# Fewer early shared-expert tiles, transposed routed tiles moved into the gates buffer, and gate-weighted output biases of the late shared tiles issued in batches of 32-row products

A Trainium2 kernel in raw Bass, reviewed for correctness before it was run.

## The reference

~~~python
import numpy as np
import jax
import jax.numpy as jnp
def _softmax(x, axis=-1):
    return jax.nn.softmax(x, axis=axis)
def _gelu(x):
    return jax.nn.gelu(x, approximate=True)
def _silu(x):
    return jax.nn.silu(x)
def _sigmoid(x):
    return jax.nn.sigmoid(x)
def _layernorm(x, axis=-1, eps=1e-05):
    m = jnp.mean(x, axis=axis, keepdims=True)
    v = jnp.var(x, axis=axis, keepdims=True)
    return (x - m) / jnp.sqrt(v + eps)
def _scatter_add(tgt, idx, src, axis=0):
    return tgt.at[idx].add(src)
def _segment_sum(src, seg, n):
    return jax.ops.segment_sum(src, seg, n)
kernel_name = 'mk_xattn_ffn_d1_seqx_r4_4ace4d'
def setup_inputs(seed: int=0):
    np.random.seed(seed)
    _w = jnp.asarray
    def _rec_inputs():
        import jax
        import jax.numpy as jnp
        _rk = jax.random.key(seed)
        x = -0.0003929 + 0.9999 * jax.random.normal(jax.random.fold_in(_rk, 1), (32, 100, 256), jnp.float32)
        _lenS = 100 - jax.random.randint(jax.random.fold_in(_rk, 7), (32,), 0, max(1, 100 // 4) + 1, jnp.int32)
        _lenS2 = 361 - jax.random.randint(jax.random.fold_in(_rk, 8), (32,), 0, max(1, 361 // 4) + 1, jnp.int32)
        _ctx_768P = jax.random.normal(jax.random.fold_in(_rk, 11), (32, 16, 192), jnp.float32)
        _ctx_768c = jax.random.dirichlet(jax.random.fold_in(_rk, 511), 0.3 * jnp.ones((16,), jnp.float32), (32, 361))
        _ctx_768t = jnp.einsum('bsk,bkd->bsd', _ctx_768c, _ctx_768P)
        _ctx_768t = _ctx_768t * jax.lax.rsqrt(jnp.mean(jnp.square(_ctx_768t)) + 1e-12) * 0.953939
        ctx_768 = -7.36909e-05 + 0.999899 * (_ctx_768t + 0.3 * jax.random.normal(jax.random.fold_in(_rk, 611), (32, 361, 192), jnp.float32))
        return (x, ctx_768)
    x, ctx_768 = _rec_inputs()
    def _L0_xattn_setup():
        import jax, jax.numpy as jnp
        import numpy as np
        EPS = 1e-05
        def layernorm(x, g, b):
            mu = jnp.mean(x, axis=-1, keepdims=True)
            var = jnp.mean(jnp.square(x - mu), axis=-1, keepdims=True)
            return (x - mu) * jax.lax.rsqrt(var + EPS) * g + b
        key = jax.random.key(seed)
        ks = jax.random.split(key, 12)
        B, L1, L2 = (8, 512, 512)
        D1, D2, E = (256, 192, 256)
        s1, s2, se = (D1 ** (-0.5), D2 ** (-0.5), E ** (-0.5))
        return {'modality1': jax.random.normal(ks[0], (B, L1, D1), jnp.float32), 'modality2': jax.random.normal(ks[1], (B, L2, D2), jnp.float32), 'ln1_g': jnp.ones((D1,), jnp.float32), 'ln1_b': jnp.zeros((D1,), jnp.float32), 'ln2_g': jnp.ones((D2,), jnp.float32), 'ln2_b': jnp.zeros((D2,), jnp.float32), 'Wq': jax.random.normal(ks[2], (D1, E), jnp.float32) * s1, 'bq': jax.random.normal(ks[3], (E,), jnp.float32) * 0.01, 'Wk': jax.random.normal(ks[4], (D2, E), jnp.float32) * s2, 'bk': jax.random.normal(ks[5], (E,), jnp.float32) * 0.01, 'Wv': jax.random.normal(ks[6], (D2, E), jnp.float32) * s2, 'bv': jax.random.normal(ks[7], (E,), jnp.float32) * 0.01, 'Wo': jax.random.normal(ks[8], (E, D1), jnp.float32) * se, 'bo': jax.random.normal(ks[9], (D1,), jnp.float32) * 0.01}
    _L0_xattn_all = _L0_xattn_setup()
    _L0_xattn_in = {k: v for k, v in _L0_xattn_all.items() if k in ('ln1_g', 'ln1_b', 'ln2_g', 'ln2_b', 'Wq', 'bq', 'Wk', 'bk', 'Wv', 'bv', 'Wo', 'bo')}
    del _L0_xattn_all
    def _L0_ffn_setup():
        import jax, jax.numpy as jnp
        import numpy as np
        B, S, DIM = (4, 512, 256)
        INTER = int(int(DIM * 4) * 0.25)
        E = 32 - 1
        K = 4 - 1
        def _gelu(t):
            return jax.nn.gelu(t, approximate=False)
        key = jax.random.key(seed)
        ks = jax.random.split(key, 12)
        s = 0.02
        return {'x': jax.random.normal(ks[0], (B, S, DIM), jnp.float32), 'ws1': jax.random.normal(ks[1], (DIM, INTER), jnp.float32) * s, 'bs1': jnp.zeros((INTER,), jnp.float32), 'ws2': jax.random.normal(ks[2], (INTER, DIM), jnp.float32) * s, 'bs2': jnp.zeros((DIM,), jnp.float32), 'We1': jax.random.normal(ks[3], (E, DIM, INTER), jnp.float32) * s, 'Be1': jnp.zeros((E, INTER), jnp.float32), 'We2': jax.random.normal(ks[4], (E, INTER, DIM), jnp.float32) * s, 'Be2': jnp.zeros((E, DIM), jnp.float32), 'Wr': jax.random.normal(ks[5], (DIM, E), jnp.float32) * s, 'br': jnp.zeros((E,), jnp.float32)}
    _L0_ffn_all = _L0_ffn_setup()
    _L0_ffn_in = {k: v for k, v in _L0_ffn_all.items() if k in ('ws1', 'bs1', 'ws2', 'bs2', 'We1', 'Be1', 'We2', 'Be2', 'Wr', 'br')}
    del _L0_ffn_all
    return {'x': x, 'ctx_768': ctx_768, 'L0_xattn_ln1_g': _L0_xattn_in['ln1_g'], 'L0_xattn_ln1_b': _L0_xattn_in['ln1_b'], 'L0_xattn_ln2_g': _L0_xattn_in['ln2_g'], 'L0_xattn_ln2_b': _L0_xattn_in['ln2_b'], 'L0_xattn_Wq': _L0_xattn_in['Wq'], 'L0_xattn_bq': _L0_xattn_in['bq'], 'L0_xattn_Wk': _L0_xattn_in['Wk'], 'L0_xattn_bk': _L0_xattn_in['bk'], 'L0_xattn_Wv': _L0_xattn_in['Wv'], 'L0_xattn_bv': _L0_xattn_in['bv'], 'L0_xattn_Wo': _L0_xattn_in['Wo'], 'L0_xattn_bo': _L0_xattn_in['bo'], 'L0_ffn_ws1': _L0_ffn_in['ws1'], 'L0_ffn_bs1': _L0_ffn_in['bs1'], 'L0_ffn_ws2': _L0_ffn_in['ws2'], 'L0_ffn_bs2': _L0_ffn_in['bs2'], 'L0_ffn_We1': _L0_ffn_in['We1'], 'L0_ffn_Be1': _L0_ffn_in['Be1'], 'L0_ffn_We2': _L0_ffn_in['We2'], 'L0_ffn_Be2': _L0_ffn_in['Be2'], 'L0_ffn_Wr': _L0_ffn_in['Wr'], 'L0_ffn_br': _L0_ffn_in['br']}
def reference(x, ctx_768, L0_xattn_ln1_g, L0_xattn_ln1_b, L0_xattn_ln2_g, L0_xattn_ln2_b, L0_xattn_Wq, L0_xattn_bq, L0_xattn_Wk, L0_xattn_bk, L0_xattn_Wv, L0_xattn_bv, L0_xattn_Wo, L0_xattn_bo, L0_ffn_ws1, L0_ffn_bs1, L0_ffn_ws2, L0_ffn_bs2, L0_ffn_We1, L0_ffn_Be1, L0_ffn_We2, L0_ffn_Be2, L0_ffn_Wr, L0_ffn_br):
    import jax
    import jax.numpy as jnp
    def _L0_xattn_ref(modality1, modality2, ln1_g, ln1_b, ln2_g, ln2_b, Wq, bq, Wk, bk, Wv, bv, Wo, bo):
        import jax, jax.numpy as jnp
        import numpy as np
        EPS = 1e-05
        def layernorm(x, g, b):
            mu = jnp.mean(x, axis=-1, keepdims=True)
            var = jnp.mean(jnp.square(x - mu), axis=-1, keepdims=True)
            return (x - mu) * jax.lax.rsqrt(var + EPS) * g + b
        E = Wq.shape[1]
        scaling = E ** (-0.5)
        x1 = layernorm(modality1, ln1_g, ln1_b)
        x2 = layernorm(modality2, ln2_g, ln2_b)
        q = x1 @ Wq + bq
        k = x2 @ Wk + bk
        v = x2 @ Wv + bv
        scores = jnp.einsum('bqe,bke->bqk', q, k) * scaling
        attn = jax.nn.softmax(scores, axis=-1)
        ctx = jnp.einsum('bqk,bke->bqe', attn, v)
        return ctx @ Wo + bo
    def _L0_ffn_ref(x, ws1, bs1, ws2, bs2, We1, Be1, We2, Be2, Wr, br):
        import jax, jax.numpy as jnp
        import numpy as np
        B, S, DIM = (4, 512, 256)
        INTER = int(int(DIM * 4) * 0.25)
        E = 32 - 1
        K = 4 - 1
        def _gelu(t):
            return jax.nn.gelu(t, approximate=False)
        shared = _gelu(x @ ws1 + bs1) @ ws2 + bs2
        aff = jax.nn.softmax(x @ Wr + br, axis=-1)
        vals, idx = jax.lax.top_k(aff, K)
        gates = jnp.sum(jax.nn.one_hot(idx, E, dtype=x.dtype) * vals[..., None], axis=-2)
        gates_e = jnp.moveaxis(gates, -1, 0)
        def step(acc, p):
            W1, B1, W2, B2, g = p
            h = _gelu(x @ W1 + B1)
            return (acc + g[..., None] * (h @ W2 + B2), None)
        routed, _ = jax.lax.scan(step, jnp.zeros_like(x), (We1, Be1, We2, Be2, gates_e))
        return shared + routed + x
    x = x + _L0_xattn_ref(_layernorm(x, axis=-1), ctx_768, L0_xattn_ln1_g, L0_xattn_ln1_b, L0_xattn_ln2_g, L0_xattn_ln2_b, L0_xattn_Wq, L0_xattn_bq, L0_xattn_Wk, L0_xattn_bk, L0_xattn_Wv, L0_xattn_bv, L0_xattn_Wo, L0_xattn_bo)
    x = x + _L0_ffn_ref(_layernorm(x, axis=-1), L0_ffn_ws1, L0_ffn_bs1, L0_ffn_ws2, L0_ffn_bs2, L0_ffn_We1, L0_ffn_Be1, L0_ffn_We2, L0_ffn_Be2, L0_ffn_Wr, L0_ffn_br)
    return x
_drawn_inputs = setup_inputs
def setup_inputs(seed=0):
    import zlib
    import numpy as np
    out = dict(_drawn_inputs(seed))
    spreads = {'L0_xattn_ln1_g': (1.0, 0.2),
     'L0_xattn_ln1_b': (0.0, 0.43),
     'L0_xattn_ln2_g': (1.0, 0.2),
     'L0_xattn_ln2_b': (0.0, 0.1),
     'L0_ffn_bs1': (0.0, 0.8),
     'L0_ffn_bs2': (0.0, 0.281),
     'L0_ffn_Be1': (0.0, 0.8),
     'L0_ffn_Be2': (0.0, 0.8),
     'L0_ffn_br': (0.0, 0.8)}
    factors = {'L0_xattn_bq': 8.0,
     'L0_xattn_bk': 64.0,
     'L0_xattn_bv': 6.722,
     'L0_xattn_bo': 6.322,
     'L0_ffn_We1': 8.0,
     'L0_ffn_We2': 8.0,
     'L0_ffn_Wr': 8.0,
     'L0_ffn_ws1': 3.004}
    for name, (base, spread) in spreads.items():
        noise = np.random.default_rng([zlib.crc32(name.encode()), seed]).standard_normal(out[name].shape)
        drawn = base * np.exp(spread * noise) if base else spread * noise
        out[name] = jnp.asarray(drawn.astype(out[name].dtype))
    for name, factor in factors.items():
        out[name] = (out[name] * factor).astype(out[name].dtype)
    return out
~~~

## The kernel before

This version passed the check below.

Parts that the change does not touch are left out, as marked.

~~~python
import concourse.bass as bass
from concourse import mybir
from contextlib import ExitStack
F32 = mybir.dt.float32
BF16 = mybir.dt.bfloat16
I32 = mybir.dt.int32
U32 = mybir.dt.uint32
ALU = mybir.AluOpType
ACT = mybir.ActivationFunctionType
AX = mybir.AxisListType
P = 128
B, LQ, LK = 32, 100, 361
D1, D2, E = 256, 192, 256
NE, TOP = 31, 3
INTER = 256
EPS = 1e-5
SCALE = float(E) ** -0.5
D2B = D2 - P
D2C = D2B + 1
KT = [P, P, LK - 2 * P]
TOKENS = B * LQ
TILES = TOKENS // P
S_E = 8
CAP = TOKENS + P
ROUTED_TILES = (TOKENS * TOP - NE) // P + NE
LIST_END = TOKENS + NE * CAP
FULL_FIRST = (TOKENS * TOP - NE * (P - 1) + P - 1) // P
REC = NE + 8
RQ = D2 + 1
QX = D2C + NE
RA, RB = D1 + 1, D1 + 1 + NE
OW = RB + NE
WHO, EXPS, DST, SUM = D1, D1 + TOP, D1 + 2 * TOP, D1 + 3 * TOP
ROW = SUM + 1
SLOTS = 4
XS = 6
SPARE = XS * P
class At:
    def __init__(self, j, r, n):
        self.j, self.r, self.n = j, r, n
        self.fixed = isinstance(j, int)
    def back(self, k):
        return At(self.j, self.r - k, self.n)
    def count(self, k=0):
        assert self.r + k >= 0
        return self.r + k if self.fixed else self.j * self.n + (self.r + k)
    def has(self, k):
        assert self.fixed or self.r >= k
        return self.r >= k
    def slot(self, m):
        return self.r % m
    def turn(self, m, k=0):
        assert self.r // m + k >= 0
        return self.r // m + k if self.fixed else self.j * (self.n // m) + (self.r // m + k)
def alone(eng):
    eng.nop(nofuse=True)
def walk(eng, step, lo, hi, n, head=0, tail=0):
    for i in range(lo, lo + head):
        step(At(0, i, n))
    passes = (hi - lo - head - tail) // n
    assert passes > 0, (lo, hi, n, head, tail)
    with eng.Fori(0, passes) as j:
        for r in range(lo + head, lo + head + n):
            step(At(j, r, n))
    for i in range(lo + head + n * passes, hi):
        step(At(0, i, n))
FIRST = [(P * t) // LQ for t in range(TILES)]
LAST = [min(B - 1, (P * t + P - 1) // LQ) for t in range(TILES)]
EARLY1, EARLY2 = 24, 18
GROUPS = [(8, 11), (0, 1), (11, 14), (1, 3), (14, 17), (3, 5), (17, 20), (5, 7), (20, 23), (7, 8), (23, 25)]
def starts(i):
    return FIRST.index(i) if i in FIRST else None
def ends(i):
    return LAST.index(i) if i in LAST else None
ALONE = [t for t in range(TILES) if LAST[t] + 5 >= B]
def batch(i):
    return i if 0 <= i < B else None
def ended(i):
    return sum(1 for b in LAST if b <= i)
def program(nc, x, ctx_t, cols, rows, wqt, wkt, wvt, wo, bo, w1, be1, w2, b2, wr, br, out):
    xs = nc.dram_tensor("expert_rows_in", [LIST_END + P, ROW], F32, kind="Internal").ap()
    routed_rows = nc.dram_tensor("routed_rows", [SPARE + TOP * TOKENS, D1], F32, kind="Internal").ap()
    flat_x = x.rearrange("b t d -> (b t) d")
    flat_out = out.rearrange("b t d -> (b t) d")
    stack = ExitStack()
    with stack:
        def sb(name, shape, dt=F32):
            return stack.enter_context(nc.sbuf_tensor(name, shape, dt))
        def ring(n, name, shape, dt=F32):
            return [sb(f"{name}{i}", shape, dt) for i in range(n)]
        def two(name, shape, dt=F32):
            return ring(2, name, shape, dt)
        def sems(*names):
            return [stack.enter_context(nc.semaphore(n)) for n in names]
        NT = ROUTED_TILES
        W = XS
        w1_all = sb("w1_all", [P, NE + 1, 2 * INTER])
        w2_all = sb("w2_all", [P, NE + 1, 2 * D1])
        tok = sb("tok", [P, 2, TOKENS])
        b1_all = sb("b1_all", [P, NE + 1, 2])
        b2_all = sb("b2_all", [P, 4, D1])
        ident = sb("ident", [P, P])
        ones, tri = sb("ones", [P, P], BF16), sb("tri", [P, P], BF16)
        gates_all = sb("gates_all", [P, 28, NE + 1])
        gates_t = sb("gates_t", [P, 7, P])
        iota_slot, iota_e, tile_no = sb("iota_slot", [P, NE]), sb("iota_e", [P, NE]), sb("tile_no", [P, 1])
        spare_no = sb("spare_no", [P, XS])
        base = sb("base", [P, TILES, D1])
        shift = sb("shift", [P, 2, 39])
        pad_row = sb("pad_row", [1, NE], I32)
        pad_rows = sb("pad_rows", [P, ROW])
        msum = two("msum", [P, NE], BF16)
        bank = [stack.enter_context(nc.psum_tensor(f"bank{i}", [P, 512], F32)) for i in range(8)]
        wqt_s, wo_s, bo_s, wk_aug, wv_aug, rows_s = (
            w2_all[:, 10 + k, :].rearrange("p (c n) -> p c n", c=2) for k in range(6))
        b1_row, b2_row = rows_s[:, 0, :], rows_s[:, 1, 0:D2]
        bo_row = bo_s[0:D2C, 0, :]
        wk_aug, wv_aug = wk_aug[:, :, 0:D2 + 1], wv_aug[:, :, 0:D2 + 1]
        over = {1: [w1_all[:, EARLY1:NE, :].rearrange("p e n -> p (e n)"), 0],
                2: [w2_all[:, EARLY2:NE, :].rearrange("p e n -> p (e n)"), 0]}
        def lend(which, parts, width):
            area, at = over[which]
# ... lines 123 to 125 left out
        c_sb = [lend(2, P, 3 * D2).rearrange("p (t d) -> p t d", d=D2) for _ in range(SLOTS)]
        z1 = [lend(2, P, D1) for _ in range(2)]
        zt0, zt1 = [lend(2, P, LK) for _ in range(2)], [lend(2, D2C, LK) for _ in range(2)]
        z = [lend(2, P, 3 * (D2 + 1)).rearrange("p (t d) -> p t d", d=D2 + 1) for _ in range(SLOTS)]
        rec = [lend(1, P, REC) for _ in range(2)]
        x_part, logit_part, exps, slotf = ([lend(1, P, NE) for _ in range(2)] for _ in range(4))
        fold_o0, fold_o1 = lend(1, P, OW), lend(1, QX, OW)
        assert over[1][1] <= 4 * INTER
        over[1][1] = 4 * INTER
        x_sb = [base[:, t, :] for t in range(TILES)]
        probs = [lend(1, LQ, LK) for _ in range(2)]
        probs_t = [lend(1, P, 3 * LQ).rearrange("p (t q) -> p t q", q=LQ) for _ in range(2)]
        z1t = [lend(1, P, 2 * P) for _ in range(2)]
        ones_f = w2_all[:, 16, 0:P]
        cols_s = sb("cols_s", [P, 16])
        g1_s, b1_s, bq_s, bk_s, bv_s = (cols_s[:, 2 * k:2 * k + 2] for k in range(5))
        g2_0, g2_1, b2_0, b2_1 = cols_s[:, 10:11], cols_s[0:D2C, 11:12], cols_s[:, 12:13], cols_s[0:D2B, 13:14]
        bo_c = cols_s[:, 14:16]
        uq = sb("uq", [P, 2])
        w1b_all = sb("w1b_all", [P, 2, 2 * INTER])
        fold_q = lend(1, P, 2 * (RQ + NE)).rearrange("p (c n) -> p c n", c=2)
        first = w1b_all.rearrange("p s n -> p (s n)")
        stats = first[:, 0:39 * 20].rearrange("p (i k n) -> p i k n", k=5, n=4)
        dst_no = first[:, 780:855].rearrange("p (t k) -> p t k", k=TOP)
        c6 = [first[:, 855 + 18 * k:873 + 18 * k].rearrange("p (k n) -> p k n", n=6) for k in range(2)]
        x6, r6 = ([first[:, 891 + 12 * j + 6 * k:897 + 12 * j + 6 * k] for k in range(2)] for j in range(2))
        br_s = first[:, 915:915 + NE]
        wr_s = lend(1, P, 2 * NE).rearrange("p (c e) -> p c e", c=2)
        centred = fold_q[:, :, RQ:RQ + NE]
        fold_t = wqt_s[:, :, 0:RQ]
        qs0, qs1 = sb("qs0", [P, 2]), sb("qs1", [QX, 2])
        x_dev = sb("x_dev", [P, 8])
        mhalf, eps_cols = sb("mhalf", [P, 5]), sb("eps_cols", [P, 5])
        negmax, negtop, rinv, rsum = two("negmax", [LQ, 1]), two("negtop", [P, 1]), two("rinv", [P, 1]), two("rsum", [P, 1])
        idx8, mask = two("idx8", [P, 8], U32), two("mask", [P, NE], BF16)
        spread = gates_t[:, 4:7, :].rearrange("p g q -> p (g q)")[:, 0:4 * TOP * NE].rearrange("p (a k e) -> p a k e", k=TOP, e=NE)
        picks, slotp = [spread[:, k] for k in range(2)], [spread[:, 2 + k] for k in range(2)]
        slot = ring(SLOTS, "slot", [P, TOP], I32)
        xt = ring(XS, "xt", [P, ROW])
        places = [tok[:, k // 4, D1 * (k % 4):D1 * (k % 4 + 1)] for k in range(8)]
        y_sb, xtt = places[0:XS], places[XS:8]
        h_sb = xt[0:SLOTS]
        up = two("up", [P, 2 * P])
        w1b = [w1b_all[:, k, :] for k in range(2)]
        cnt_i, cnt_s = sb("cnt_i", [P, 2, NE], I32), sb("cnt_s", [P, 2, NE], I32)
        ntile, cum, below, unit = (xt[4][:, 2 * NE * k:2 * NE * (k + 1)] for k in range(4))
        row0 = xt[5][0:1, 0:2 * NT].rearrange("p (k t) -> p k t", k=2)
        own_full = xt[5][:, 2 * NT:2 * NT + NE]
        tcol = sb("tcol", [P, 8])
        diag = sb("diag", [P, 3, NT], BF16)
        table, tile_e = sb("table", [1, 2, NT], I32), gates_all.rearrange("p k e -> p (k e)")[:, 0:NT]
        token = ring(XS, "token", [P, 1], I32)
        mine, gate, inverse = two("mine", [P, 2, TOP]), two("gate", [P, 2]), two("inverse", [P, 1])
        FIRST_ROWS = 20
        rows1 = w1_all[:, 0:30, :].rearrange("p e n -> p (e n)").rearrange("p (t k n) -> p t k n", k=TOP, n=D1)
        rows2 = w2_all[:, 0:9, :].rearrange("p e n -> p (e n)")[:, 0:6 * TOP * D1].rearrange("p (t k n) -> p t k n", k=TOP, n=D1)
        zt_ps0, zt_ps1 = bank[2], bank[3]
        probs_ps, rank_ps = bank[4][:, 0:3 * LQ], bank[4][:, 320:320 + NE]
        mix_ps, mix2_ps, h_ps = bank[5][:, 0:LQ], bank[7][:, 384:384 + LQ], bank[5][:, 256:256 + 2 * P]
        z1_ps, q_ps = bank[6][:, 0:2 * P], bank[6][:, 2 * P:4 * P]
        attn_ps = bank[7][:, 0:OW]
        down_ps = [bank[0][:, 0:D1], bank[1][:, 0:D1]]
        up_ps = [bank[2][:, 0:2 * P], bank[3][:, 0:2 * P]]
        tile_ps = [bank[4][:, 0:2 * P], bank[5][:, 0:2 * P]]
        last_ps = [bank[k][:, 0:D1] for k in (4, 5, 6, 7, 1, 0)]
        count_ps, table_ps = bank[4][:, 0:NE], bank[5][:, 0:3 * NT]
        query_weights_in, value_weights_in, cols_in, small_in, made, shared_in, expert_in = sems(
            "query_weights_in", "value_weights_in", "cols_in", "small_in", "made", "shared_in", "expert_in")
        router_in, router_ready, fold_t_made, fold_t_ready, router_made, x_dev_made, x_part_made, parts_read = sems(
            "router_in", "router_ready", "fold_t_made", "fold_t_ready", "router_made", "x_dev_made", "x_part_made", "parts_read")
        x_in = sems(*[f"x_in{s}" for s in range(8)])
        c_in = sems(*[f"c_in{s}" for s in range(SLOTS)])
        scattered = sems(*[f"scattered{s}" for s in range(SLOTS)])
        (aug_ready, folds_made, fold_q_ready, qs_ready, folds_ready, dve_chain, ctx_stat6, x_stat6, ctx_stats, ctx_var, ctx_rstd,
         ctx_norm, x_norm) = sems(
            "aug_ready", "folds_made", "fold_q_ready", "qs_ready", "folds_ready", "dve_chain", "ctx_stat6", "x_stat6", "ctx_stats",
            "ctx_var", "ctx_rstd", "ctx_norm", "x_norm")
# ... lines 203 to 213 left out
        (counts_made, late_steps, pads_ready, pads_out, pool_pads_out, diag_made, table_spread, table_made, gates_transposed,
         gates_t_copied) = sems(
            "counts_made", "late_steps", "pads_ready", "pads_out", "pool_pads_out", "diag_made", "table_spread", "table_made",
            "gates_transposed", "gates_t_copied")
        tile_in = sems(*[f"tile_in{s}" for s in range(XS)])
        put = sems(*[f"put{s}" for s in range(XS)])
        base_scaled, first_shifts, last_shifts = sems("base_scaled", "first_shifts", "last_shifts")
        (tile_transposed, tile_t_copied, w1_ready, up_made, act_made, down_made, y_made, token_ready, picked,
         inverse_made, gate_made) = sems(
            "tile_transposed", "tile_t_copied", "w1_ready", "up_made", "act_made", "down_made", "y_made", "token_ready",
            "picked", "inverse_made", "gate_made")
        rows_in = sems(*[f"rows_in{g}" for g in range(len(GROUPS))])
        shared_added, sum_made, final_out = sems("shared_added", "sum_made", "final_out")
        MADE = 28
        IDENT_MADE = 4
        LATE = 21
        STEPS = range(-2, B + 5)
        assert len(STEPS) == 39
        w1_order, w2_order = list(range(EARLY1)), list(range(EARLY2))
        FILL_STEP, SHIFT_STEP = 24, 20
        EXPERT_DMAS = EARLY1 + EARLY2 + 5
        PADS_SP, PADS_POOL = range(0, 20), range(20, NE)
# ... lines 236 to 257 left out
        def _(sp):
# ... lines 259 to 277 left out
            def step(i):
# ... lines 279 to 286 left out
                if i == FILL_STEP + 2:
                    sp.dma_start(w1_all[:, NE, :], w1[NE]).then_inc(shared_in, 16)
                    sp.dma_start(w2_all[:, NE, :], w2[NE]).then_inc(shared_in, 16)
                if 1 <= i <= len(w1_order):
                    e = w1_order[i - 1]
                    sp.dma_start(w1_all[:, e, :], w1[e]).then_inc(expert_in, 16)
                if 1 <= i <= len(w2_order):
                    e = w2_order[i - 1]
                    if e == 10:
                        sp.wait_ge(folds_ready, 2)
                        alone(sp)
                    sp.dma_start(w2_all[:, e, :], w2[e]).then_inc(expert_in, 16)
            def late1(lo, hi):
                sp.dma_start(w1_all[:, lo:hi, :], w1[lo:hi].rearrange("e p n -> p e n")).then_inc(expert_in, 16)
            def late2(lo, hi):
                sp.dma_start(w2_all[:, lo:hi, :], w2[lo:hi].rearrange("e p n -> p e n")).then_inc(expert_in, 16)
            def late_weights(i):
                if i == B - 1:
# ... lines 305 to 330 left out
            def load(t):
                s = t.slot(XS)
                if t.has(XS):
                    sp.wait_ge(y_made, t.count(S_E + 1 - XS))
                alone(sp)
                first = table_entry(sp, t, 1, LIST_END)
                sp.dma_start(xt[s][:, :], xs[bass.ds(first, P), :]).then_inc(tile_in[s], 16)
            for t in range(FULL_FIRST):
                load(At(0, t, W))
# ... lines 340 to 345 left out
            for s in range(XS):
                sp.wait_ge(put[s], len(range(s, NT, XS)) * 16)
            for g, (lo, hi) in enumerate(GROUPS):
                rows = routed_rows[SPARE + TOP * lo * P:SPARE + TOP * hi * P, :]
                sp.dma_start(rows_at(lo, hi).rearrange("p t k n -> p t (k n)"),
                             rows.rearrange("(t p k) n -> p t (k n)", p=P, k=TOP)).then_inc(rows_in[g], 16)
            for g, (lo, hi) in enumerate(GROUPS):
                if lo < S_E:
                    sp.wait_ge(sum_made, TOP * g + TOP)
                else:
                    sp.wait_ge(shared_added, late_tiles.index(hi - 1) + 1)
                alone(sp)
                sp.dma_start(flat_out[lo * P:hi * P, :].rearrange("(t p) n -> p t n", p=P), base[:, lo:hi, :]).then_inc(final_out, 16)
            sp.wait_ge(final_out, len(GROUPS) * 16)
        @block.gpsimd
        def _(pool):
# ... lines 362 to 443 left out
            def put_rows(t):
                sx = t.slot(XS)
                pool.wait_ge(token_ready, t.count(1))
                pool.wait_ge(y_made, t.count(S_E + 1))
                alone(pool)
                pool.indirect_dma_start(routed_rows, bass.IndirectOffsetOnAxis(ap=token[sx][:, 0:1], axis=0),
                                        y_sb[sx], None).then_inc(put[sx], 16)
            for t in range(NT):
                put_rows(At(0, t, W))
# ... lines 453 to 456 left out
        def _(act):
# ... lines 458 to 472 left out
            for q in range(4):
                act.dma_start(b2_all[q * 32:q * 32 + NE + 1, q, :], b2).then_inc(small_in, 16)
            def step(i):
                b = batch(i)
# ... lines 477 to 513 left out
                if b is not None:
                    act.wait_ge(mix1_made, b + 1)
                    act.activation(tok[:, 0, of_batch(b)], mix_ps, ACT.Copy)
                b = batch(i - 1)
                if b is not None:
# ... lines 519 to 524 left out
                if b is not None:
                    act.wait_ge(mix_made, b + 1)
                    act.activation(tok[0:D2C, 1, of_batch(b)], mix2_ps[0:D2C, :], ACT.Copy).then_inc(mix_copied, 1)
                t = starts(i)
                if t is not None:
                    if t == 0:
                        act.wait_ge(qs_ready, 1)
                    act.wait_ge(q_made, t + 1)
                    act.activation(tok[:, 0, cut(t)], q_ps[:, 0:P], ACT.Identity, bias=qs0[:, 1:2], scale=qs0[:, 0:1])
                    act.activation(tok[0:QX, 1, cut(t)], q_ps[0:QX, P:2 * P], ACT.Identity, bias=qs1[:, 1:2],
                                   scale=qs1[:, 0:1]).then_inc(q_copied, 1)
                t = ends(i - 5)
                if t is not None:
                    act.wait_ge(h_transposed, t + 1)
                    act.activation(tok[:, :, cut(t)], h_ps.rearrange("p (c q) -> p c q", c=2), ACT.Copy).then_inc(h_t_copied, 1)
                x = starts(i + 1)
                if x is not None:
# ... lines 542 to 544 left out
                    met = st(i - 1)
                    act.activation(x_dev[:, x % 8:x % 8 + 1], met[:, 3, 2:3], ACT.Copy, scale=met[:, 3, 3:4]).then_inc(x_dev_made, 1)
                t = ends(i - 4)
                if t is not None:
                    act.wait_ge(top_vals, t + 1)
                    act.activation(negtop[t % 2][:, :], rec[t % 2][:, NE:NE + 1], ACT.Copy, scale=-1.0).then_inc(neg_made, 1)
            def scale_base(t):
                i = LAST[t] + 5
                act.activation(base[:, t, :], base[:, t, :], ACT.Identity, bias=shift[:, 1, i:i + 1],
                               scale=shift[:, 0, i:i + 1]).then_inc(base_scaled, 1)
            def gelu(u, e):
                s = u.slot(2)
                act.wait_ge(up_made, u.count(1))
                if u.has(2):
                    act.wait_ge(down_made, u.count(-1))
                for m in range(2):
                    ins = act.activation(up[s][:, m * P:m * P + P], up_ps[s][:, m * P:m * P + P], ACT.Gelu,
                                         bias=b1_all[:, e, m:m + 1].rearrange("p o n -> p (o n)"))
                ins.then_inc(act_made, 1)
            def gelu_shared(u):
                gelu(At(0, u, W), bass.ds(NE, 1))
            for i in STEPS:
                if i == B + 1:
                    act.wait_ge(gates_transposed, 4)
                    act.activation(gates_t[:, 0:4, :].rearrange("p g q -> p (g q)"), bank[6][:, :], ACT.Copy).then_inc(gates_t_copied, 1)
                step(i)
                if SHIFT_STEP + 2 <= i < SHIFT_STEP + 2 + S_E:
                    t = i - SHIFT_STEP - 2
                    act.wait_ge(first_shifts, 3)
                    act.wait_ge(h_made, t + 1)
                    scale_base(t)
                if i == B + 1:
                    gelu_shared(0)
                    gelu_shared(1)
            for u in range(2, S_E):
                gelu_shared(u)
                if u == 7:
                    act.wait_ge(gates_transposed, 7)
                    act.activation(gates_t[:, 4:7, :].rearrange("p g q -> p (g q)"), bank[7][:, 0:3 * P],
                                   ACT.Copy).then_inc(gates_t_copied, 1)
            def copy_t(t):
                s = t.slot(2)
                act.wait_ge(tile_transposed, t.count(1))
                act.wait_ge(up_made, t.count(S_E - 1))
                act.activation(xtt[s][:, :], tile_ps[s], ACT.Copy).then_inc(tile_t_copied, 1)
            def routed(t):
                copy_t(t.back(-1))
                e = bass.ds(table_entry(act, t, 0, NE - 1), 1)
                gelu(t.back(-S_E), e)
            act.wait_ge(table_made, 1)
            copy_t(At(0, 0, W))
            act.wait_ge(last_shifts, 2)
            act.wait_ge(h_made, TILES)
            for t in range(NT - 1):
                routed(At(0, t, W))
                if t % 2 == 1 and S_E + t // 2 < TILES:
                    scale_base(S_E + t // 2)
            t = At(0, NT - 1, W)
            gelu(t.back(-S_E), bass.ds(table_entry(act, t, 0, NE - 1), 1))
            for k in range(len(late_tiles)):
                gelu_shared(S_E + NT + k)
        @block.vector
        def _(dve):
            def step(i):
                new, met, rated = batch(i + 2), batch(i + 1), batch(i - 1)
                new_x, met_x = starts(i + 2), starts(i + 1)
                mixed, routed, ranked = ends(i - 3), ends(i - 4), ends(i - 5)
                if new is not None:
                    dve.wait_ge(c_in[new % SLOTS], (new // SLOTS + 1) * 16)
                    for k in range(3):
                        ins = dve.bn_stats(c6[new % 2][:, k, :], c_sb[new % SLOTS][:, k, :])
                    ins.then_inc(ctx_stat6, 1)
                if mixed is not None:
                    m2 = mixed % 2
                    dve.wait_ge(attn_made, mixed + 1)
                    dve.reciprocal(rinv[m2][:, :], attn_ps[:, D1:D1 + 1]).then_inc(rinv_made, 1)
                    dve.wait_ge(x_dev_made, mixed + 1)
                    dve.tensor_scalar(x_part[m2][:, :], attn_ps[:, RB:RB + NE], x_dev[:, mixed % 8:mixed % 8 + 1], None,
                                      ALU.mult).then_inc(x_part_made, 1)
                if mixed is not None:
                    dve.wait_ge(rinv_made, mixed + 1)
                    dve.scalar_tensor_tensor(base[:, mixed, :], attn_ps[:, 0:D1], rinv[m2][:, 0:1], x_sb[mixed], ALU.mult,
                                             ALU.add).then_inc(resid_made, 1)
                    dve.wait_ge(x_part_made, mixed + 1)
# ... lines 629 to 633 left out
                if rated is not None:
                    s = rated % 2
                    dve.wait_ge(scores_made, rated + 1)
                    dve.tensor_reduce(negmax[s][:, :], bank[s][0:LQ, 0:LK], AX.X, ALU.max, negate=True).then_inc(rowmax_made, 1)
                if routed is not None:
                    r2, r4 = routed % 2, routed % SLOTS
# ... lines 640 to 729 left out
            def evac_shared(u):
                dve.wait_ge(down_made, u + 1)
                dve.wait_ge(base_scaled, u + 1)
                dve.tensor_tensor(base[:, u, :], base[:, u, :], down_ps[u % 2], ALU.add).then_inc(y_made, 1)
            steps = [0]
            def late(ins):
# ... lines 736 to 741 left out
            dve.memset(g2_1[D2B:D2C, :], 1.0).then_inc(dve_chain, 1)
            dve.memset(fold_o0[:, D1:OW], 0.0).then_inc(dve_chain, 1)
            dve.memset(fold_o1[0:QX, 0:RB], 0.0).then_inc(dve_chain, 1)
            dve.memset(fold_o1[0:D2B, RB:OW], 0.0).then_inc(dve_chain, 1)
# ... lines 746 to 748 left out
            dve.wait_ge(dve_chain, 7)
            dve.memset(fold_o1[D2B:D2C, D1:D1 + 1], 1.0).then_inc(dve_chain, 1)
            dve.tensor_scalar(g1_s, g1_s, (1.0 + EPS) ** -0.5, None, ALU.mult)
            dve.wait_ge(query_weights_in, 16 * 2)
# ... lines 753 to 775 left out
            dve.tensor_scalar(fold_o0[:, 0:D1], bank[5][:, 0:D1], g2_0, None, ALU.mult)
            dve.tensor_scalar(fold_o1[0:D2C, 0:D1], bank[5][0:D2C, D1:2 * D1], g2_1, None, ALU.mult).then_inc(dve_chain, 1)
            dve.wait_ge(dve_chain, 11)
            dve.tensor_tensor(fold_o1[D2B:D2C, 0:D1], fold_o1[D2B:D2C, 0:D1], bo_row[D2B:D2C, :], ALU.add).then_inc(folds_ready, 1)
            dve.wait_ge(small_in, 16 * 6)
            for i in STEPS[3:]:
# ... lines 782 to 826 left out
            late(dve.tensor_copy(table[0:1, 0, :], table_ps[0:1, 2 * NT:3 * NT]))
            dve.nop(nofuse=True).then_inc(table_made, 1)
            dve.wait_ge(gates_transposed, 7)
            late(dve.tensor_copy(tile_e[:, :], table_ps[:, 2 * NT:3 * NT]))
            assert steps[0] == LATE, steps[0]
            def fetch_w1(n):
                e = table_entry(dve, n, 0, NE - 1)
                if n.has(2):
                    dve.wait_ge(up_made, n.count(S_E - 1))
                dve.tensor_copy(w1b[n.slot(2)][:, :], w1_all[:, bass.ds(e, 1), :].rearrange("p o n -> p (o n)"))\
                   .then_inc(w1_ready, 1)
            def evac(t):
                s, sx = t.slot(2), t.slot(XS)
                dve.wait_ge(down_made, t.count(S_E + 1))
                dve.wait_ge(inverse_made, t.count(1))
                dve.wait_ge(gate_made, t.count(1))
                dve.tensor_scalar(y_sb[sx], down_ps[s], gate[s][:, 0:1], inverse[s][:, 0:1], ALU.mult,
                                  ALU.mult).then_inc(y_made, 1)
            def tile(t, more=True):
                s, sx = t.slot(2), t.slot(XS)
                dve.wait_ge(tile_in[sx], t.turn(XS, 1) * 16)
                own_rows = xt[sx][:, EXPS:EXPS + 2 * TOP].rearrange("p (a k) -> p a k", k=TOP)
                dve.scalar_tensor_tensor(mine[s][:, :, :], xt[sx][:, WHO:WHO + TOP].unsqueeze(1).to_broadcast([P, 2, TOP]),
# ... lines 850 to 856 left out
                if t.has(XS):
                    dve.wait_ge(put[sx], t.turn(XS) * 16)
                dve.tensor_tensor(token[sx][:, :], gate[s][:, 1:2], spare_no[:, sx:sx + 1], ALU.max).then_inc(token_ready, 1)
                evac(t)
# ... lines 861 to 877 left out
            def add_late(k):
                t = late_tiles[k]
                dve.wait_ge(down_made, S_E + NT + k + 1)
                dve.tensor_tensor(base[:, t, :], base[:, t, :], last_ps[k % 6], ALU.add).then_inc(shared_added, 1)
            for g, (lo, hi) in enumerate(GROUPS):
                dve.wait_ge(rows_in[g], 16)
# ... lines 884 to 892 left out
        def _(pe):
# ... lines 894 to 937 left out
            def step(i):
# ... lines 939 to 987 left out
                if t is not None:
# ... lines 989 to 993 left out
                    pe.matmul(rank_ps, tri[:, :], mask[s][:, :], start=True, stop=False)
                    pe.matmul(rank_ps, ones[:, :], msum[s][:, :], start=False, stop=True).then_inc(rank_made, 1)
                t = starts(i)
                if t is not None:
# ... lines 998 to 1007 left out
                if t is not None:
# ... lines 1009 to 1013 left out
                    pe.matmul(attn_ps, tok[:, 0, cut(t)], fold_o0[:, :], start=True, stop=False)
                    pe.matmul(attn_ps, tok[0:QX, 1, cut(t)], fold_o1[:, :], start=False, stop=True).then_inc(attn_made, 1)
                t = ends(i - 5)
                if t is not None:
# ... lines 1018 to 1024 left out
            def up_shared(u, t):
                s = u % 2
                pe.wait_ge(h_t_copied, t + 1)
                if u >= 2:
                    pe.wait_ge(act_made, u - 1)
                for m in range(2):
                    for c in range(2):
                        mm = pe.matmul(up_ps[s][:, m * P:m * P + P], w1_all[:, NE, c * INTER + m * P:c * INTER + m * P + P],
                                       tok[:, c, cut(t)], start=(c == 0), stop=(c == 1))
                mm.then_inc(up_made, 1)
            def down_shared(u, t, to):
                s = u % 2
                pe.wait_ge(act_made, u + 1)
                pe.wait_ge(gates_t_copied, 1 if t < 16 else 2)
                for m in range(2):
                    pe.matmul(to, up[s][:, m * P:m * P + P], w2_all[:, NE, m * D1:(m + 1) * D1], start=(m == 0), stop=False)
                pe.matmul(to, gates_t[:, t // 4, :], b2_all[:, t % 4, :], start=False, stop=True)\
                  .then_inc(down_made, 1)
            def early(u):
                if u >= 2:
                    pe.wait_ge(y_made, u - 1)
                down_shared(u, u, down_ps[u % 2])
            def turn_gates(lo, hi, to):
# ... lines 1048 to 1081 left out
            pe.wait_ge(slot_sum, TILES)
            pe.matmul(count_ps, ones[:, :], mask[(TILES - 1) % 2][:, :], start=True, stop=False)
            pe.matmul(count_ps, ones[:, :], msum[(TILES - 1) % 2][:, :], start=False, stop=True).then_inc(counts_made, 1)
            up_shared(3, 3)
            early(2)
# ... lines 1087 to 1090 left out
            pe.wait_ge(h_t_copied, TILES)
            pe.matmul(table_ps, ones[:, :], diag[:, :, :].rearrange("p k t -> p (k t)"), start=True, stop=True).then_inc(table_spread, 1)
            up_shared(5, 5)
            early(4)
            pe.wait_ge(parts_read, TILES)
            turn_gates(4, 7, bank[7])
            for u in range(6, S_E):
                up_shared(u, u)
                early(u - 1)
# ... lines 1100 to 1102 left out
            def transposes(t):
                s, sx = t.slot(2), t.slot(XS)
                pe.wait_ge(tile_in[sx], t.turn(XS, 1) * 16)
                if t.has(2):
                    pe.wait_ge(tile_t_copied, t.count(-1))
                for c in range(2):
                    mm = pe.transpose(tile_ps[s][:, c * P:c * P + P], xt[sx][:, c * P:c * P + P], ident[:, :])
                mm.then_inc(tile_transposed, 1)
            def up_product(t):
                s = t.slot(2)
                pe.wait_ge(tile_t_copied, t.count(1))
                pe.wait_ge(act_made, t.count(S_E - 1))
                pe.wait_ge(w1_ready, t.count(1))
                w = w1b[s]
                for m in range(2):
                    for c in range(2):
                        mm = pe.matmul(up_ps[s][:, m * P:m * P + P], w[:, c * INTER + m * P:c * INTER + m * P + P],
                                       xtt[s][:, c * P:c * P + P], start=(c == 0), stop=(c == 1))
                mm.then_inc(up_made, 1)
            def down_product(t):
                s = t.slot(2)
                e = bass.ds(table_entry(pe, t, 0, NE - 1), 1)
                pe.wait_ge(act_made, t.count(S_E + 1))
                pe.wait_ge(y_made, t.count(S_E - 1))
                for m in range(2):
                    w = w2_all[:, e, m * D1:(m + 1) * D1].rearrange("p o n -> p (o n)")
                    mm = pe.matmul(down_ps[s], up[s][:, m * P:m * P + P], w, start=(m == 0), stop=(m == 1))
                mm.then_inc(down_made, 1)
            def three(t):
                transposes(t.back(-2))
                up_product(t.back(-1))
                down_product(t)
            transposes(At(0, 0, W))
            transposes(At(0, 1, W))
            up_product(At(0, 0, W))
            early(S_E - 1)
            for t in range(NT - 2):
                three(At(0, t, W))
            up_product(At(0, NT - 1, W))
            down_product(At(0, NT - 2, W))
            up_shared(S_E + NT, late_tiles[0])
            down_product(At(0, NT - 1, W))
            for k, t in enumerate(late_tiles):
                u = S_E + NT + k
                if k + 1 < len(late_tiles):
                    up_shared(u + 1, late_tiles[k + 1])
                if k in (4, 5):
                    pe.wait_ge(y_made, S_E + NT - 5 + k)
                if k >= 6:
                    pe.wait_ge(shared_added, k - 5)
                down_shared(u, t, last_ps[k % 6])
def kernel(**inputs):
    import numpy as np
    import concourse.bacc as bacc
    from concourse.bass_utils import run_bass_kernel_spmd
    get = {k.replace("L0_xattn_", "").replace("L0_ffn_", "ffn_"): np.asarray(v) for k, v in inputs.items()}
    def column(v, n=2):
        return v.reshape(n, -1).T
    def expert(shared, each):
        w = np.concatenate([each, shared[None]])
        return w.reshape(w.shape[0], 2, P, w.shape[2]).transpose(0, 2, 1, 3).reshape(w.shape[0], P, -1)
    ctx = np.zeros((B, 3 * P, D2), np.float32)
    ctx[:, 0:LK] = get["ctx_768"]
    cols = np.zeros((P, 16), np.float32)
    for k, name in enumerate(("ln1_g", "ln1_b", "bq", "bk", "bv")):
        cols[:, 2 * k:2 * k + 2] = column(get[name])
    cols[:, 14:16] = column(get["bo"])
    for k, name in ((10, "ln2_g"), (12, "ln2_b")):
        cols[:, k], cols[0:D2B, k + 1] = get[name][0:P], get[name][P:D2]
    rows = np.zeros(2 * D1, np.float32)
    rows[0:D1], rows[D1:D1 + D2] = get["ln1_b"], get["ln2_b"]
    be1 = np.concatenate([get["ffn_Be1"], get["ffn_bs1"][None]])
    arrays = {
        "x": get["x"], "ctx": ctx.reshape(B, 3, P, D2).transpose(0, 2, 1, 3).reshape(B, P, 3 * D2), "cols": cols,
        "rows": rows, "wqt": get["Wq"].T, "wkt": get["Wk"].T, "wvt": get["Wv"].T,
        "wo": get["Wo"], "bo": get["bo"][None],
        "w1": expert(get["ffn_ws1"], get["ffn_We1"]),
        "be1": be1.reshape(NE + 1, 2, P).transpose(2, 0, 1),
        "w2": expert(get["ffn_ws2"], get["ffn_We2"]),
        "b2": np.concatenate([get["ffn_Be2"], get["ffn_bs2"][None]]),
        "wr": get["ffn_Wr"], "br": get["ffn_br"],
    }
    nc = bacc.Bacc("TRN2", target_bir_lowering=False, num_devices=1)
    args, given = [], {}
    for name, a in arrays.items():
        a = np.ascontiguousarray(a)
        given[f"in_{name}"] = a
        args.append(nc.dram_tensor(f"in_{name}", a.shape, mybir.dt.from_np(a.dtype), kind="ExternalInput").ap())
    args.append(nc.dram_tensor("out_0", (B, LQ, D1), F32, kind="ExternalOutput").ap())
# ... lines 1192 to 1195 left out
~~~

## The change

The change shortens the early shared-expert phase from eight token tiles to six, so more shared work fills the tail while routed rows are gathered. The six routed output buffers then fit in the `tok` columns of those six tiles, and the two transposed-input buffers move to `gates_all`, which is dead once its transposes are done. In the tail, each tile's bias product contracts only the 32 partitions that hold its gates. Three such products are issued together into three banks, so that neighbouring row groups of the array can overlap, and the two main products then accumulate on top.

~~~diff
--- before.py
+++ after.py
@@ -19,9 +19,9 @@
 D2C = D2B + 1
 KT = [P, P, LK - 2 * P]
 TOKENS = B * LQ
 TILES = TOKENS // P
-S_E = 8
+S_E = 6
 CAP = TOKENS + P
 ROUTED_TILES = (TOKENS * TOP - NE) // P + NE
 LIST_END = TOKENS + NE * CAP
 FULL_FIRST = (TOKENS * TOP - NE * (P - 1) + P - 1) // P
@@ -66,9 +66,10 @@
         step(At(0, i, n))
 FIRST = [(P * t) // LQ for t in range(TILES)]
 LAST = [min(B - 1, (P * t + P - 1) // LQ) for t in range(TILES)]
 EARLY1, EARLY2 = 24, 18
-GROUPS = [(8, 11), (0, 1), (11, 14), (1, 3), (14, 17), (3, 5), (17, 20), (5, 7), (20, 23), (7, 8), (23, 25)]
+GROUPS = [(6, 9), (0, 1), (9, 12), (1, 2), (12, 15), (2, 3), (15, 18), (3, 4), (18, 20), (4, 6), (20, 23), (23, 25)]
+BATCH = 3
 def starts(i):
     return FIRST.index(i) if i in FIRST else None
 def ends(i):
     return LAST.index(i) if i in LAST else None
@@ -161,10 +162,10 @@
         spread = gates_t[:, 4:7, :].rearrange("p g q -> p (g q)")[:, 0:4 * TOP * NE].rearrange("p (a k e) -> p a k e", k=TOP, e=NE)
         picks, slotp = [spread[:, k] for k in range(2)], [spread[:, 2 + k] for k in range(2)]
         slot = ring(SLOTS, "slot", [P, TOP], I32)
         xt = ring(XS, "xt", [P, ROW])
-        places = [tok[:, k // 4, D1 * (k % 4):D1 * (k % 4 + 1)] for k in range(8)]
-        y_sb, xtt = places[0:XS], places[XS:8]
+        y_sb = [tok[:, k // 3, D1 * (k % 3):D1 * (k % 3 + 1)] for k in range(XS)]
+        xtt = [gates_all.rearrange("p k e -> p (k e)")[:, 128 + D1 * k:128 + D1 * (k + 1)] for k in range(2)]
         h_sb = xt[0:SLOTS]
         up = two("up", [P, 2 * P])
         w1b = [w1b_all[:, k, :] for k in range(2)]
         cnt_i, cnt_s = sb("cnt_i", [P, 2, NE], I32), sb("cnt_s", [P, 2, NE], I32)
@@ -577,9 +578,9 @@
                     gelu_shared(0)
                     gelu_shared(1)
             for u in range(2, S_E):
                 gelu_shared(u)
-                if u == 7:
+                if u == S_E - 1:
                     act.wait_ge(gates_transposed, 7)
                     act.activation(gates_t[:, 4:7, :].rearrange("p g q -> p (g q)"), bank[7][:, 0:3 * P],
                                    ACT.Copy).then_inc(gates_t_copied, 1)
             def copy_t(t):
@@ -1141,17 +1142,29 @@
             up_product(At(0, NT - 1, W))
             down_product(At(0, NT - 2, W))
             up_shared(S_E + NT, late_tiles[0])
             down_product(At(0, NT - 1, W))
+            def late_biases(first):
+                lot = late_tiles[first:first + BATCH]
+                for k, t in enumerate(lot, first):
+                    if k in (4, 5):
+                        pe.wait_ge(y_made, S_E + NT - 5 + k)
+                    if k >= 6:
+                        pe.wait_ge(shared_added, k - 5)
+                for k, t in enumerate(lot, first):
+                    q = 32 * (t % 4)
+                    pe.matmul(last_ps[k % 6], gates_t[q:q + NE + 1, t // 4, :], b2_all[q:q + NE + 1, t % 4, :], start=True, stop=False)
             for k, t in enumerate(late_tiles):
                 u = S_E + NT + k
+                s = u % 2
                 if k + 1 < len(late_tiles):
                     up_shared(u + 1, late_tiles[k + 1])
-                if k in (4, 5):
-                    pe.wait_ge(y_made, S_E + NT - 5 + k)
-                if k >= 6:
-                    pe.wait_ge(shared_added, k - 5)
-                down_shared(u, t, last_ps[k % 6])
+                if k % BATCH == 0:
+                    late_biases(k)
+                pe.wait_ge(act_made, u + 1)
+                for m in range(2):
+                    mm = pe.matmul(last_ps[k % 6], up[s][:, m * P:m * P + P], w2_all[:, NE, m * D1:(m + 1) * D1], start=False, stop=(m == 1))
+                mm.then_inc(down_made, 1)
 def kernel(**inputs):
     import numpy as np
     import concourse.bacc as bacc
     from concourse.bass_utils import run_bass_kernel_spmd
~~~

## The check

The check is the build for the chip, then a run in the instruction-level simulator with its race detector on. The run must end, and the outputs must be finite and agree with the reference within bounds. The ways it can end:

A. it passes
B. a data race: two accesses to the same memory (SBUF, PSUM or DRAM) that nothing orders, a PSUM bank conflict among them
C. a semaphore race: a wait that different increments can meet, or an increment or clear that is not ordered with a wait and can change what the wait sees
D. deadlock or hang: instructions wait on each other for ever, whether the build finds the cycle, the simulator stops, or the run times out
E. NaN or inf turns up in an output or on the way
F. wrong values: finite, but they differ from the reference by more than the check allows
G. a read of memory that was never written or still holds another tile's data, or an access out of bounds
H. the build refuses the kernel: no space, an operand or instruction that the hardware rules do not allow, or a check of the builder such as low-precision accumulation
I. the chip stops the program with an error

## The review, before the run

**Bias products (least trusted).** `pe.matmul(last_ps[k % 6], gates_t[q:q + NE + 1, t // 4, :], b2_all[q:q + NE + 1, t % 4, :], start=True, stop=False)` has K=32 and `q` in {0, 32, 64, 96}. Both operands start at the same partition. The Trainium skill's TensorE page allows row tiles at all four positions and takes the position from the operands. Tile 7 (`k`=1) already lands on partition 96. No visible line uses that start for a PE operand, so a builder refusal is the main risk.

The values agree with the old form. `b2_all` block `t % 4` is filled only at partitions `q*32..q*32+31`, and the other rows of the full-height product had to contribute nothing.

**PSUM groups.** The lots are `k`=0-2, 3-5, and so on, on banks 4,5,6 and then 7,1,0. Each full lot therefore opens three groups in three different banks. `up_shared` writes only banks 2 and 3 in between, so no `start=True` clears an open group. Main products use `start=False`, and `stop` comes on `m == 1`. Row groups inside a lot are distinct (for example 2,3,0), and each writes its own bank.

**Bank reuse.**
- Banks 4 and 5: `up_product(NT-1)` waited for `tile_t_copied` 105, so ACT's last reads are over.
- Banks 6 and 7: ACT's gate copies precede `copy_t(0)` on ACT, and PE has seen that copy.
- Bank 1 (`k`=4) waits `y_made` S_E+NT-1, the evacuation of tile 103. Bank 0 (`k`=5) waits S_E+NT, tile 104. Both match `down_ps[t%2]`.
- `k`>=6 waits `shared_added` `k-5`, so `add_late(k-6)` is done.

**Dropped wait.** The late path no longer waits for `gates_t_copied` 2 before reading groups 4 to 6. ACT writes that region before `copy_t(0)`, and PE waits for `tile_t_copied` in `up_product(0)`. The order holds transitively. The old code already relied on this chain for bank 7 at `k`=3.

**Deadlock in the tail.** The lot at 6 needs `shared_added` 3, which comes from group (6,9). The lot at 9 needs 6 from (9,12), the lot at 12 needs 9 from (12,15), the lot at 15 needs 12 from (15,18), and the lot at 18 needs 13 from (18,20). Each group needs only down products already issued by an earlier lot. `down_made` still rises once per tile. This assumes that DVE adds late tiles in `GROUPS` order, which the output waits suggest.

**S_E = 6.**
- Parity stays even, so `up_ps` and `down_ps` slots agree with the counts.
- PE runs early(0..4), skips the empty `range(6, S_E)`, then runs early(5) after `up_product(0)`.
- ACT's `u == S_E - 1` fires at 5. `gates_transposed` 7 needs early(4), so act_made 5 and y_made 3, both available.
- `load` waits `y_made` t+1, the evacuation of t-6.
- `scale_base` covers 0..5 in the steps and 6..24 by routed t=37.
- The remaining doubt is a literal 8 or 7 in omitted DVE lines.

**Buffers.** `y_sb` covers `tok` columns 0..767 of both halves, exactly tiles 0..5. `evac(0)` waits `down_made` 7, after all six early up products. Late tiles start at column 768. `xtt` takes `gates_all` columns 128..639 of 896, and `tile_e` takes 0..104. ACT waits `gates_transposed` 7 before its first `xtt` write. Reuse is guarded by `up_made` `t.count(S_E - 1)`.

**Groups.** The twelve ranges cover 0..25 once. There are 19 late tiles, and no range crosses `FIRST_ROWS` = 20. One more semaphore is used.

**Numerics.** Only the fp32 summation order changes.

Chances: A 62, B 6, C 2, D 6, E 1, F 4, G 2, H 16, I 1.
Forecast: A.

## The result

The version failed with a data race.

~~~text
PsumBankConflict: PSUM bank conflict (core 0): PE WRITE(bank5) and the earlier DVE READ(bank5) both use PSUM bank 5, partitions 0-31, and nothing orders them: the earlier instruction is DVE instruction #911 and engine PE is only synchronized with DVE instructions through #910. Two engines may not access one 2048-byte PSUM bank within the same 32-partition quadrant at the same time, reads included and whether or not their bytes overlap (here partitions 0-127 on DVE and 0-127 on PE): the bank is one single-ported RAM per partition and the hardware does not arbitrate. On trn2 the NEFF runs to completion and NRT reports TRAINIUM_NC_ERROR_TYPE_PSUM_COLLISION (NRT_EXEC_COMPLETED_WITH_ERR, code 1004), a colliding read can return corrupted data and a colliding Activation or DVE write is mostly dropped; measured for every pairing of a PE write, an Activation read or write and a DVE read or write in one block, clean across quadrants and across banks. Order the two with a semaphore wait, or put them on different banks. (neuron-cc's scheduler fences such pairs, in a pass concourse does not run; Tile serializes the accesses to each PSUM bank.)
Prior Instruction I-9557 : DVE TensorCopy wait:S[gates_transposed]>=7 out=[dt.float32@gates_all_set:[[896, 128], [1, 105]]] in=[dt.float32@bank5_set+210:[[512, 128], [1, 105]]]  update:S[late_steps]++1
Current Instruction I-14356 :  PE Matmult wait:S[tile_in1]>=16 out=[dt.float32@bank5_set:[[512, 128], [1, 128]]] in=[dt.float32@ident_set:[[128, 128], [1, 128]], dt.float32@xt1_set:[[266, 128], [1, 128]]] start_tensor_calc=True stop_tensor_calc=True is_transpose=True tile_size=(128, 128) tile_position=(0, 0) 
~~~

## The repair

A later version passed the same check. Against the failing version:

~~~diff
--- before.py
+++ after.py
@@ -1128,18 +1128,19 @@
                 for m in range(2):
                     w = w2_all[:, e, m * D1:(m + 1) * D1].rearrange("p o n -> p (o n)")
                     mm = pe.matmul(down_ps[s], up[s][:, m * P:m * P + P], w, start=(m == 0), stop=(m == 1))
                 mm.then_inc(down_made, 1)
             def three(t):
                 transposes(t.back(-2))
                 up_product(t.back(-1))
                 down_product(t)
             transposes(At(0, 0, W))
+            pe.wait_ge(late_steps, LATE)
             transposes(At(0, 1, W))
             up_product(At(0, 0, W))
             early(S_E - 1)
             for t in range(NT - 2):
                 three(At(0, t, W))
             up_product(At(0, NT - 1, W))
             down_product(At(0, NT - 2, W))
             up_shared(S_E + NT, late_tiles[0])
             down_product(At(0, NT - 1, W))
~~~

## Why

**The two accesses.** Bank 5 has two uses here. First it holds `table_ps`, declared in `count_ps, table_ps = bank[4][:, 0:NE], bank[5][:, 0:3 * NT]`. Later it holds `tile_ps[1]`, which is `bank[5][:, 0:2 * P]`.

The last read of the first use is `late(dve.tensor_copy(tile_e[:, :], table_ps[:, 2 * NT:3 * NT]))`. NT is (9600 - 31) // 128 + 31 = 105, so it reads 105 columns from column 210. That is the tool's `bank5_set+210:[[512, 128], [1, 105]]` with output to `gates_all`. It starts only after `dve.wait_ge(gates_transposed, 7)`.

The write is the first half (`c` = 0) of `transposes(At(0, 1, W))`. For t = 1 the input is `xt[1]`, the bank is 5, and the wait is `tile_in[1]` at 16, all as the message prints.

**Why nothing orders them.** `transposes` waits for `tile_in`, and for `tile_t_copied` only if `t.has(2)`, which is false for t = 1. Neither names the DVE copy. The tool says PE knows DVE only up to #910, one before the copy, #911. The `nop` that raises `table_made` stands just before the copy, so the likely path is `table_made`, then the SP load, then `tile_in`. That path is inferred.

**What S_E = 6 removed.** The loop `for u in range(6, S_E):` ran twice before and now runs zero times. Its calls were `early(5)` and `early(6)`, and `early` does `pe.wait_ge(y_made, u - 1)`. They waited for `y_made` 4 and 5.

The last such wait before the transposes is now that of `early(4)`, for 3. Those three evacuations must precede the copy on DVE: `early(4)` comes before `turn_gates(4, 7, bank[7])`, and the copy waits for the seventh gate transpose. So `y_made` 3 can never cover the copy, whereas 4 or 5 can, if a later `evac_shared` follows the copy on DVE.

The old version passed, and among PE's printed waits this loop holds the only ones on DVE that were lost ahead of the first two transposes. So one of them carried the order by accident. The remaining `early(S_E - 1)`, which waits for 4, comes after both transposes.

**The repair.** `pe.wait_ge(late_steps, LATE)` stands between the first two transposes. The tool shows the copy's update as `S[late_steps]++1`, and `assert steps[0] == LATE` follows that copy directly, so it is the 21st late step. The wait passes only after the read has ended.

This is a real order and a cure, independent of how many shared tiles run early. It cannot close a cycle through `gates_transposed`, because `turn_gates(4, 7, bank[7])` comes earlier in PE's order. `transposes(At(0, 0, W))` may stay ahead of the wait, since it writes bank 4.

The repair is that one line. The 32-row bias products, the batches, the new `y_sb` and `xtt` places and the new `GROUPS` stand unchanged in the version that passed, and none of them takes a printed wait away ahead of `transposes(At(0, 1, W))`, so nothing ties them to this failure.

**Not settled.** The exact positions of the `evac_shared` calls on DVE, and the identity of #910, are inferences from order and from the old pass.

## On a chip

It can do harm on a chip: the Trainium skill's PSUM page says a TensorE write and a VectorE read in one bank and quadrant at once raise `PSUM_COLLISION`, with status 1004 and wrong read data. By the code, the second half of the same transpose writes columns 128 to 255 of bank 5, so it could also overwrite columns 210 to 255, the first 46 entries of the table, before DVE reads them. Whether the two meet in time on silicon is not run.

## The review in hindsight

The review saw the exact place and passed over it: "PE runs early(0..4), skips the empty `range(6, S_E)`, then runs early(5) after `up_product(0)`." It checked parity and liveness there, and assumed that a loop with no trips takes away only work. It takes away `y_made` 4 and 5 as well.

The review even held the number it needed, "act_made 5 and y_made 3", but used it only to show that `gates_transposed` 7 is reachable. The same number is the most that PE had learnt from DVE through `y_made` by then.

"Bank reuse" covered banks 4 and 5 only for `last_ps` in the tail. The first routed write into bank 5 against the last `table_ps` read was never listed. "Buffers" noted that `tile_e` takes columns 0 to 104 of `gates_all`, but looked at the copy's destination and not at its source.

Printed code shows the open pair: `table_ps` on bank 5, the copy out of it into `tile_e`, `tile_ps` on bank 5, and `transposes`, which has no direct wait on DVE for t < 2. The `evac_shared` calls are among the lines left out, so that the old order rested on this loop could only be inferred. That the printed lines of the new code showed no direct edge could be seen, though lines 1100 to 1102, which stand just before `transposes`, are left out. B got 6 and H got 16, with the doubt spent on partition 96.

## What to carry to other kernels

When a constant shrinks a loop, list the waits in the trips that vanish and ask, for each, which later instruction relied on it. A wait on one buffer's semaphore may be the only thing that orders another bank.

For every PSUM bank with two uses, name the last reader of the first use on each engine and the first writer of the second, and find the wait between them. The first trips deserve separate care, because guards such as `if t.has(2)` are off there. Where no wait covers the last reader, directly or through a chain, waiting on the semaphore that this reader raises itself orders the two.
